# A change to a kernel

A Trainium2 kernel in Tile. Each change is traced through the code before it is run; then its result is given, and at the end why.

## The inputs

From the reference program:

~~~python
kernel_name = 'mk_gnn_resnorm_d2_gnn_r8_1fa59f'
~~~

The reference program's inputs, by name, type and shape:

~~~text
x: float32 [6250, 128]
src: int32 [100000]
dst: int32 [100000]
edge_attr_128: float32 [100000, 128]
edge_weight: float32 [100000]
L0_gnn_W1: float32 [128, 128]
L0_gnn_b1: float32 [128]
L0_gnn_W2: float32 [128, 128]
L0_gnn_b2: float32 [128]
L1_gnn_fc_w: float32 [128, 128]
L1_gnn_fc_r_w: float32 [128, 128]
L1_gnn_attn_w: float32 [1, 384]
L1_gnn_loop_w: float32 [128, 128]
~~~

## The kernel

This version passes the check below. Parts that the changes do not touch are left out, as marked.

~~~python
from contextlib import ExitStack
import concourse.bass as bass
import concourse.tile as tile
from concourse import mybir
from concourse.bass import ds
from concourse.masks import make_identity
from concourse._compat import with_exitstack
F32 = mybir.dt.float32
BF16 = mybir.dt.bfloat16
I32 = mybir.dt.int32
AF = mybir.ActivationFunctionType
OP = mybir.AluOpType
AX = mybir.AxisListType
DVE = mybir.EngineType.DVE
PSUM = bass.MemoryType.PSUM
DRAM = bass.MemoryType.DRAM
P = 128
# ... lines 18 to 21 left out
TC = 16
CC = P * TC
NL = CC // P
WC = 144
# ... lines 26 to 30 left out
TE = 4
# ... lines 32 to 34 left out
def gnn_kernel(ctx, tc, x, src, dst, ea, ew, W1, b1, W2, b2, fcw, fcrw, attn, loopw, out):
    nc = tc.nc
    N, D = x.shape
    E = src.shape[0]
    assert D == P
    NB = -(-N // P)
    NP = max(N + WC, NB * P)
# ... lines 42 to 47 left out
    CF, crem = divmod(E, CC)
    assert crem % TC == 0 and CC <= 2 * crem
    NC = CF + 1
    assert 9 <= NC <= 64
    batches, c0 = [], 0
# ... lines 53 to 56 left out
    NT = len(batches)
    GP = N // P // 4
    BP = 4 * GP
    HB = BP // 2
    G = GP + GS
    F = 5
    GE, NBE = G + G % 2, NB + NB % 2
    NF = GE * F + GS
# ... lines 65 to 74 left out
    const = ctx.enter_context(tc.tile_pool(name="const", bufs=1))
# ... lines 76 to 79 left out
    dram = ctx.enter_context(tc.tile_pool(name="dram", bufs=1, space=DRAM))
    keep = ctx.enter_context(tc.tile_pool(name="keep", bufs=1))
# ... lines 82 to 84 left out
    zd = dram.tile([N, D], F32, name="zd")
# ... lines 86 to 99 left out
    WJ = WC + J
    iota_i = ed.tile([P, WJ], I32, name="iota_i")
    nc.gpsimd.iota(iota_i, pattern=[[1, WJ]], base=0, channel_multiplier=0)
    iota = const.tile([P, WJ], F32, name="iota")
# ... lines 104 to 118 left out
    nc.gpsimd.iota(iotap_i, pattern=[[0, 2]], base=0, channel_multiplier=1)
# ... lines 120 to 130 left out
    before = const.tile([P, P], F32, name="before")
    behind = const.tile([P, P], F32, name="behind")
# ... lines 133 to 148 left out
    wfrT = const.tile([P, D], F32, name="wfrT")
# ... lines 150 to 162 left out
    place = keep.tile([P, NL // 8, NC], F32, name="place")
# ... lines 164 to 166 left out
    blks = keep.tile([P, NC, NL], BF16, name="blks")
    dots = keep.tile([P, NC, TC], F32, name="dots")
    asr = keep.tile([P, NC * NL + 2], F32, name="asr")
    same = keep.tile([P, NT, P + 1], BF16, name="same")
# ... lines 171 to 176 left out
    def load_rows(eng, to, of, spread=True):
# ... lines 178 to 188 left out
    def store_blocks(eng, table, of, b0, n):
        b1_ = min(b0 + n, NB)
        full = min(b1_, NB - 1)
# ... lines 192 to 195 left out
    def load_blocks(to, of):
        full = (NB - 1) * P
# ... lines 198 to 205 left out
    def twice(of):
        return of[..., None].to_broadcast([*of.shape, 2])
    def equal_to(out, of, n, row=iotab):
        row = row[:, :n].rearrange("p (h d) -> p h d", d=2)
        some = [P, of.shape[1], n // 2, 2]
# ... lines 211 to 213 left out
        some = [P, TC, k, GE // 2, 2]
# ... lines 215 to 217 left out
    def parts(to, of, eng, copy=nc.vector.tensor_copy):
# ... lines 219 to 226 left out
    def load_some(eng, to, of, b0, n):
        full = min(b0 + n, NB - 1)
# ... lines 229 to 232 left out
    def transpose_blocks(pool, to, of, first=0, count=NB):
# ... lines 234 to 254 left out
        ps = ps_pool.tile([NB, P], F32, name="mm")
# ... lines 256 to 262 left out
        at = slice(b0 * P, b0 * P + row.shape[-1])
# ... lines 264 to 269 left out
        at = slice(b0 * P, min((b0 + n) * P, N))
        nc.vector.tensor_scalar(acc[:, at], acc[:, at], cols[:, 0:1], 0.0, op0=OP.add, op1=OP.max)
    def scaled(acc, pool):
        rows = [by_dinv(acc, b0, 4, pool) for b0 in range(0, NB, 4)]
# ... lines 274 to 282 left out
    def dinv_row(b0, n, pool, bufs=2):
# ... lines 284 to 286 left out
        nc.sync.dma_start(row[:, :w], flat[None, b0 * P : b0 * P + w].to_broadcast([P, w]))
        return row[:, :w]
    def table_of(inT, w, table, hot, acc, pool, wp, beside=None):
        nc.vector.memset(acc[:, N:], 0.0)
        dinv_rows = {}
        def row_ahead(b0):
            if b0 < NB:
                dinv_rows[b0] = dinv_row(b0, 4, wp, 4 if hot is not None else 2)
        for k in range(0, 12 if hot is not None else 4, 4):
            row_ahead(k)
        for b0 in range(0, NB, 4):
            some = blocks[b0 : b0 + 4]
            n = sum(nb for _, nb in some)
            at = slice(b0 * P, b0 * P + n)
            row = dinv_rows.pop(b0)
            row_ahead(b0 + (12 if hot is not None else 4))
# ... lines 303 to 307 left out
            st = wp.tile([P, 4, D], F32, name="rows", bufs=3)
            if beside:
                for b, nb in some:
                    nc.scalar.activation(st[:nb, b - b0, :], ps[:nb, b - b0, :], AF.Copy, scale=dinv[:nb, b : b + 1])
            else:
                for p, k in whole(some, b0):
                    of = slice(b0 + k.start, b0 + k.stop)
                    nc.vector.tensor_tensor(st[:p, k, :], ps[:p, k, :],
                                            dinv[:p, of, None].to_broadcast([p, k.stop - k.start, D]), op=OP.mult)
            store_blocks(nc.sync, table, st, b0, 4)
            if hot is not None and b0 < BP:
                split_parts(hot[:, b0 : b0 + 4], st, wp)
            nc.vector.tensor_mul(acc[:, at], psT[:, :n], row)
            if beside:
                beside()
# ... lines 323 to 341 left out
    def whole(some, b0):
        n = sum(nb == P for _, nb in some)
        return [(P, slice(0, n))] * (n > 0) + [(some[-1][1], slice(n, n + 1))] * (n < len(some))
    def x1_of(acc, b0, n, xp, pool, to_hot):
        some = blocks[b0 : b0 + n]
        w = sum(nb for _, nb in some)
        at = slice(b0 * P, b0 * P + w)
        xt = xp.tile([P, 4, D], F32, name="xt")
        load_some(nc.sync, xt, x, b0, n)
        scale = by_dinv(acc, b0, n, xp)
        next(scale)
        yield
        next(scale, None)
        nc.scalar.activation(acc[:, at], acc[:, at], AF.Sigmoid, bias=cols[:, 1:2])
        yield
        ps = pool.tile([P, 4, D], F32, name="mm")
# ... lines 358 to 362 left out
        yield from normed(xt, some, b0, xp)
        store_blocks(nc.sync, x1d, xt, b0, n)
        yield
        x1T = xp.tile([P, 512], F32, name="x1T")
        ps = pool.tile([P, 512], F32, name="mm")
        for b, nb in some:
            nc.tensor.transpose(ps[:, (b - b0) * P : (b - b0) * P + nb], xt[:nb, b - b0, :], ident[:nb, :nb])
        nc.scalar.copy(x1T[:, :w], ps[:, :w])
        yield
        st = xp.tile([P, 4, D], F32, name="zrows")
        for k0 in range(0, len(some), 2):
# ... lines 374 to 376 left out
                k = b - b0 - k0
                nc.tensor.matmul(ps[:nb, k, :], x1T[:, (b - b0) * P : (b - b0) * P + nb], wfT, start=True, stop=True)
            for p, k in whole(two, b0 + k0):
                to = slice(k0 + k.start, k0 + k.stop)
                nc.scalar.copy(st[:p, to, :], ps[:p, k, :D])
                nc.vector.tensor_copy(asd[:p, b0 + to.start : b0 + to.stop, :], ps[:p, k, D:])
        store_blocks(nc.sync, zd, st, b0, n)
        yield
        ps = pool.tile([P, 512], F32, name="mm")
        nc.tensor.matmul(ps[:, :w], wfl, x1T[:, :w], start=True, stop=True)
        nc.scalar.copy(acc[:, at], ps[:, :w])
        if to_hot and b0 < BP:
            m = min(n, BP - b0)
            part = xp.tile([P, 4, 3, D], BF16, name="part", bufs=1)
            nc.scalar.copy(part[:, :m, 0, :], st[:, :m])
            yield
            left = xp.tile([P, 4, D], F32, name="low")[:, :m]
            nc.vector.tensor_sub(left, st[:, :m], part[:, :m, 0, :])
            nc.vector.tensor_copy(part[:, :m, 1, :], left)
            nc.vector.tensor_sub(part[:, :m, 2, :], left, part[:, :m, 1, :])
            nc.sync.dma_start(hz[:, b0 : b0 + m], part[:, :m])
    def out_of(sum_x, sum_r, b0, n, xp, pool, tag):
        some = blocks[b0 : b0 + n]
        fin = xp.tile([P, 4, D], F32, name="fin", bufs=1)
        load_some(nc.sync, fin, x1d, b0, n)
        yield
        agg = pool.tile([P, 4, D], F32, name="agg", tag=tag)
        for b, nb in some:
            of = slice(b * P, b * P + nb)
            if sum_r is not None:
                nc.tensor.matmul(agg[:nb, b - b0, :], sum_r[:, of], wfrT, start=True, stop=False)
            nc.tensor.matmul(agg[:nb, b - b0, :], sum_x[:, of], ident, start=sum_r is None, stop=True)
        for p, k in whole(some, b0):
            nc.vector.scalar_tensor_tensor(fin[:p, k, :], agg[:p, k, :], 0.0, fin[:p, k, :], op0=OP.max, op1=OP.add)
        yield
        yield from normed(fin, some, b0, xp)
        store_blocks(nc.sync, out, fin, b0, n)
    class Pieces:
        def __init__(self, start):
            self.ahead = [(min((b0 + n) * P, N), start(b0, n)) for b0, n in groups]
            self.at = None
            next(self.ahead[0][1])
        def go(self, low, steps):
            while steps > 0:
                if self.at is None:
                    if not self.ahead or self.ahead[0][0] > low:
                        return
                    self.at = self.ahead.pop(0)[1]
                    if self.ahead:
                        next(self.ahead[0][1])
                if next(self.at, self) is self:
                    self.at = None
                steps -= 1
        def finish(self):
            left = [self.at] * (self.at is not None) + [piece for _, piece in self.ahead]
            self.at, self.ahead = None, []
            while left:
                left = [piece for piece in left if next(piece, self) is not self]
    def pick(c, mask, hot, ps_g, wp, gots=4):
        rows = []
        for g0 in range(0, GP, 4):
            n = min(4, GP - g0)
            ps = ps_g.tile([P, 4, D], F32, name="g")
            for g in range(n):
                for k in range(3):
                    for q in range(4):
                        picked = nc.tensor.matmul(ps[32 * q : 32 * q + 32, g, :],
                                         mask[:, (g0 + g) * P + 32 * q : (g0 + g) * P + 32 * q + 32],
                                         hot[:, 4 * (g0 + g) + q, k, :], start=k == 0, stop=k == 2)
            got = wp.tile([P, 4, D], F32, name="got", bufs=gots)
            for g in range(n):
                nc.scalar.activation(got[:, g, :], ps[:, g, :], AF.Copy, scale=swt[:, c, g0 + g : g0 + g + 1])
            rows += [got[:, g, :] for g in range(n)]
            if g0 + 8 <= GP:
                most = picked
        return rows, most, picked
    def bring(c, table, wp, fars, behind=None):
        rows = []
        for g in range(GS):
            got = wp.tile([P, D], F32, name="far", bufs=fars)
            brought = nc.gpsimd.indirect_dma_start(
                out=got, out_offset=None, in_=table[:, :],
                in_offset=bass.IndirectOffsetOnAxis(ap=sidx[:, c, g : g + 1], axis=0))
            if behind is not None:
                tc.add_manual_dep(brought.ins, behind.ins.name,
                                  mybir.DependencyInfo(mybir.DependencyClass.Sync, mybir.DependencyReason.DATA),
                                  reason="rows by DMA beside the sums behind it")
            rows.append(got)
        return rows
    def sum_masks(c, wp, halved=True, nears=2):
        NEAR = GP * WC
        wm = wp.tile([P, NEAR + FARS], F32, name="wm")
        fb = wp.tile([P, FARS], BF16, name="fb", bufs=nears)
        if halved:
            wb = wp.tile([P, NEAR], BF16, name="wb", bufs=nears)
            equal_to(wb.rearrange("p (g w) -> p g w", w=WC), sdst[:, c, :GP], WC, iota1)
            half = GP // 2 * WC
            for n0 in (0, half):
                nc.scalar.copy(wm[:, n0 : n0 + half], wb[:, n0 : n0 + half])
        else:
            nc.vector.tensor_tensor(wm[:, :NEAR].rearrange("p (g w) -> p g w", w=WC),
                                    iota[:, None, 1 : WC + 1].to_broadcast([P, GP, WC]),
                                    sdst[:, c, :GP, 0:1].to_broadcast([P, GP, WC]), op=OP.is_equal)
        masks_ = [(0, wm[:, g * WC : g * WC + WC]) for g in range(GP)]
        if c < CF:
            some = [P, GS, FW // 2, 2]
            nc.vector.tensor_tensor(fb.rearrange("p (g h d) -> p g h d", g=GS, d=2),
                                    fiota.rearrange("p g (h d) -> p g h d", d=2),
                                    sdst[:, c, GP:, None, :].to_broadcast(some), op=OP.is_equal)
        at = 0
        for g, (n0, w) in enumerate(far_parts[c]):
            m, b = wm[:, NEAR + at : NEAR + at + w], fb[:, at : at + w]
            if c >= CF:
                nc.vector.tensor_tensor(b, iota[:, 1 + n0 : 1 + n0 + w],
                                        sdst[:, c, GP + g, 0:1].to_broadcast([P, w]), op=OP.is_equal)
            nc.scalar.activation(m, b, AF.Copy, scale=swt[:, c, GP + g : GP + g + 1])
            masks_.append((n0, m))
            at += w
        return masks_
    def scatter(held, ps_w):
        rows, wm = held
        ps = ps_w.tile([P, WC], F32, name="win")
        for g, (row, (n0, m)) in enumerate(zip(rows, wm)):
            done = nc.tensor.matmul(ps[:, n0 : n0 + m.shape[-1]], row, m, start=g == 0, stop=g == len(rows) - 1)
            if g == 0:
                begun = done
        return ps, begun
    def add_in(acc, c, sums):
        ps, _ = sums
        at = cbase_of(c)
        nc.vector.tensor_add(acc[:, ds(at, WC)], acc[:, ds(at, WC)], ps)
# ... lines 508 to 513 left out
    with tc.tile_pool(name="prep", bufs=1) as prep, tc.tile_pool(name="ps_p", bufs=3, space=PSUM) as ps_mm, \
            tc.tile_pool(name="ps_s", bufs=2, space=PSUM) as ps_sm:
        dst_i = prep.tile([NC, CC], I32, name="dst_i")
# ... lines 517 to 527 left out
        for to, of in ((w1, W1), (w2, W2), (wf, fcw), (wfr, fcrw), (wl, loopw)):
# ... lines 529 to 619 left out
        ps = ps_mm.tile([P, 4, D], F32, name="mm")
# ... lines 621 to 630 left out
    hot_pool = hotp.enter_context(tc.tile_pool(name="hot", bufs=1))
    deg3 = hot_pool.tile([P, NP], F32, name="deg3", tag="hot")[0:3, :]
    acc1 = accp1.tile([P, NP], F32, name="acc1", tag="A")
    BATCH = 7
    sorts, c0 = [], 0
# ... lines 636 to 641 left out
    sp = sorting.enter_context(tc.tile_pool(name="sort", bufs=2))
# ... lines 643 to 654 left out
    def plan_batch(at, c0, n):
        cs = range(c0, c0 + n)
        some = slice(c0, c0 + n)
        of = {}
# ... lines 659 to 674 left out
        def add_up(c):
            oh, a2, a4, a8 = of.pop(("count", c))
            ps = ps_r.tile([P, 2, 512], F32, name="r")
            for h in range(2):
                ks = slice(h * HB, h * HB + HB)
                full = ps[:, h, : HB * TC].rearrange("p (k t) -> p k t", t=TC)
# ... lines 681 to 722 left out
            of["slots"] = sp.tile([P, BATCH, NF], F32, name="slots")
# ... lines 724 to 726 left out
        def spread_edges(c):
            rec2 = of.pop(("rec2", c))
            ohm = sp.tile([P, TC, P], BF16, name="ohm")
# ... lines 730 to 732 left out
            put = sp.tile([P, TC, NF + NF % 2], BF16, name="put")
# ... lines 734 to 737 left out
        def gather_slots(c):
            ohm, put = of.pop(("put", c))
# ... lines 740 to 743 left out
        def keep_slots():
            slots = of["slots"]
            field = slots[:, :n, : GE * F].rearrange("p c (f g) -> p c f g", f=F)[:, :, :, :G]
            of["sr"] = sr = sp.tile([P, BATCH * GP], BF16, name="sr")
# ... lines 748 to 755 left out
            nc.tensor.matmul(ps[: n * GP, :], of.pop("sr")[:, : n * GP], identb, start=True, stop=True)
# ... lines 757 to 778 left out
    at = 0
    for c0, n in sorts:
        at = plan_batch(at, c0, n)
    done = [0]
# ... lines 783 to 799 left out
    with tc.tile_pool(name="xs0", bufs=1) as xp, tc.tile_pool(name="ps_d", bufs=2, space=PSUM) as ps_mm, \
            tc.tile_pool(name="ps_dw", bufs=2, space=PSUM) as ps_w, tc.tile_pool(name="ps_dd", bufs=1, space=PSUM) as ps_dd:
# ... lines 802 to 809 left out
        with tc.high_priority():
            for c0 in range(0, NC, 7):
                n = min(7, NC - c0)
                ms = xp.tile([P, 7, WJ], BF16, name="dm", bufs=2)
# ... lines 814 to 817 left out
                    ps = ps_w.tile([3, WC], F32, name="win")
# ... lines 819 to 833 left out
    hot = hot_pool.tile([P, BP, 3, D], BF16, name="hot", tag="hot")
    with tc.tile_pool(name="tab1", bufs=1) as xp, tc.tile_pool(name="ps_t1", bufs=5, space=PSUM) as ps_mm:
        table_of(acc1, w1, g1, hot, acc1, ps_mm, xp, lambda: sort_to(min(done[0] + 1, len(plan))))
    TL = TC - TE
    def dots_of(et, c0, n, ts):
        some = [(P, c0, min(n, CF - c0))] * (c0 < CF) + [(crem // TC, CF, 1)] * (c0 + n > CF)
        for p, c, m in some:
            part = et[:p, c - c0 : c - c0 + m]
# ... lines 842 to 851 left out
    def early_dots(pool):
        ets, late = {}, slice(TL, TC)
        def load(c):
            if c < NC:
                ets[c] = pool.tile([P, 1, TE, D], F32, name="ee")
# ... lines 857 to 865 left out
    with tc.tile_pool(name="conv", bufs=2) as wp, tc.tile_pool(name="ps_g", bufs=3, space=PSUM) as ps_g, \
            tc.tile_pool(name="ps_w", bufs=2, space=PSUM) as ps_w:
# ... lines 868 to 872 left out
        pieces = Pieces(lambda b0, n: layer1_of(acc1, b0, n, wp))
        held, win = None, None
        with tc.manual_schedule():
            for c in range(NC):
                to = steps_now(c)
                sort_to(done[0] + (to - done[0]) // 3)
                rows, _, picked = pick(c, mask, hot, ps_g, wp, 6)
# ... lines 880 to 886 left out
                if held is not None:
                    win = scatter(held, ps_w)
                held = rows, wm
# ... lines 890 to 898 left out
    acc2 = leftB.enter_context(tc.tile_pool(name="accp2", bufs=1)).tile([P, NP], F32, name="acc2")
    first = ctx.enter_context(ExitStack())
    edge_rows = ctx.enter_context(ExitStack())
    kp = first.enter_context(tc.tile_pool(name="slots2", bufs=3))
    slots_of = {}
    def load_mask(c):
        if c < NC:
            slots_of[c] = kp.tile([P, GP * P], BF16, name="mask")
            nc.sync.dma_start(slots_of[c], masks[c])
    load_mask(0)
    load_mask(1)
    ap_ = edge_rows.enter_context(tc.tile_pool(name="arp", bufs=2))
    ets = {}
    def load_chunk(c):
        if c < NC:
            ets[c] = ap_.tile([P, 1, TL, D], F32, name="et")
            load_edges(ets[c], c, 1, slice(0, TL))
    load_chunk(0)
    with tc.tile_pool(name="tab2", bufs=2) as wp, tc.tile_pool(name="ps_t", bufs=6, space=PSUM) as ps_mm:
        table_of(acc1, w2, g2, hot, acc2, ps_mm, wp)
        for _ in ahead:
# ... lines 920 to 923 left out
    with tc.tile_pool(name="conv2", bufs=2) as wp, tc.tile_pool(name="rows2", bufs=1) as rp, tc.tile_pool(name="x1p", bufs=2) as xp, \
            tc.tile_pool(name="ps_g2", bufs=4, space=PSUM) as ps_g, \
            tc.tile_pool(name="ps_w2", bufs=2, space=PSUM) as ps_w, tc.tile_pool(name="ps_m2", bufs=2, space=PSUM) as ps_mm:
        def row_work():
            h_i = rp.tile([P, NT, P + 2], I32, name="h_i", tag="i")
            nc.vector.memset(h_i, -1)
            for b, (c0, n) in enumerate(batches):
                at = lambda r: (c0 * NL + r - 1) * P - 1
                rows = [r for r in range(n * NL + 2) if at(r) >= 0 and at(r) + P + 2 <= E]
# ... lines 933 to 958 left out
            nc.vector.tensor_reduce(odd[:NC, 0:1], falls[:, : CC - 1], AX.X, OP.max)
# ... lines 960 to 971 left out
            nc.vector.tensor_tensor(dp, dp, off[:, :, None].to_broadcast([NC, NL // 2, 2 * P]), op=OP.subtract)
            offc = rp.tile([NC, NL // 2], F32, name="offc")
            nc.vector.tensor_tensor(offc, off, off[:, 0:1].to_broadcast([NC, NL // 2]), op=OP.subtract)
            yield
            nc.vector.tensor_reduce(odd[:NC, 2:3], d_f, AX.X, OP.max)
            nc.vector.tensor_scalar(odd[:NC, 2:3], odd[:NC, 2:3], float(WS), None, op0=OP.is_ge)
            yield
            by_partition(ps_mm, lambda t, ps: nc.scalar.copy(rels[:, :, t], ps), lambda t: ds_[:, t, :])
            ps = ps_mm.tile([P, NL // 8, 64], F32, name="mm")
            for s in range(NL // 2):
                q = s % 4
                nc.tensor.matmul(ps[WS * q : WS * q + WS, s // 4, :NC], offc[:, s : s + 1].to_broadcast([NC, WS]),
                                 ident[:NC, :NC], start=True, stop=True)
            nc.vector.tensor_scalar(place, ps[:, :, :NC], iotaq, None, op0=OP.add)
            yield
            s_i = rp.tile([NC, CC], I32, name="s_i", tag="i")
# ... lines 988 to 990 left out
            s_b = rp.tile([NC, CC], BF16, name="s_b", tag="b")
# ... lines 992 to 994 left out
            s_j = rp.tile([NC, CC], I32, name="s_j", tag="i")
# ... lines 996 to 1000 left out
            by_partition(ps_mm, lambda t, ps: nc.scalar.copy(blks[:, :, t], ps), lambda t: ds_[:, t, :])
        rows_of = row_work()
        nc.gpsimd.memset(asd, 0.0)
        pieces = Pieces(lambda b0, n: x1_of(acc2, b0, n, xp, ps_mm, True))
        held = None
        with tc.manual_schedule():
            far = bring(0, g2, wp, 15)
            for c in range(NC):
                ready = lows[max(c - 1, 0)]
                load_mask(c + 2)
                load_chunk(c + 1)
                rows, most, _ = pick(c, slots_of.pop(c), hot, ps_g, wp, 6)
                rows += far
                if c + 1 < NC:
                    far = bring(c + 1, g2, wp, 15, most)
                if held is not None:
                    win = scatter(held, ps_w)
                new = rows, sum_masks(c, wp, halved=False)
                pieces.go(ready, 1)
                dots_of(ets.pop(c), c, 1, slice(0, TL))
                next(rows_of, None)
                pieces.go(ready, 1)
                if held is not None:
                    add_in(acc2, c - 1, win)
                held = new
            for _ in rows_of:
                pass
            load_mask(0)
            load_mask(1)
            add_in(acc2, NC - 1, scatter(held, ps_w))
            pieces.finish()
# ... lines 1032 to 1036 left out
    with tc.tile_pool(name="look", bufs=2) as lp, tc.tile_pool(name="conv3", bufs=2) as wp, \
            tc.tile_pool(name="mov", bufs=2) as mp, tc.tile_pool(name="outp", bufs=2) as xp, \
            tc.tile_pool(name="ps_g3", bufs=3, space=PSUM) as ps_g, tc.tile_pool(name="ps_w3", bufs=1, space=PSUM) as ps_w, \
            tc.tile_pool(name="ps_r3", bufs=1, space=PSUM) as ps_r, tc.tile_pool(name="ps_k3", bufs=1, space=PSUM) as ps_k, \
            tc.tile_pool(name="ps_c3", bufs=2, space=PSUM) as ps_c:
        MB = max(n for _, n in batches)
        zero = lp.tile([1, P], F32, name="zero", bufs=1)
# ... lines 1044 to 1046 left out
        a_d = lp.tile([P, 3, J, NB], BF16, name="a_d", bufs=1)
        for j in range(J):
            ps = ps_c.tile([P, 3, NB], F32, name="rec")
            nc.tensor.matmul(ps, wide[:, P + j : 2 * P + j], adp[:, 1, :, :NB], start=True, stop=j == 0)
            if j:
                nc.tensor.matmul(ps, wide[:, j : P + j], adp[:, 1, :, 1:], start=False, stop=True)
            nc.scalar.copy(a_d[:, :, j, :], ps)
        rks = {}
        HC, AHEAD = CC // 2, 4
        def sources(i):
            if i < 2 * NC:
                rks[i] = lp.tile([P, HC], BF16, name="rk", bufs=AHEAD + 2)
                nc.sync.dma_start(rks[i], srow[i // 2, None, i % 2 * HC : (i % 2 + 1) * HC].to_broadcast([P, HC]))
        def span(b):
            c0, n = batches[b]
            return c0 + (b > 0), min(c0 + n, NC - 1)
        fours = [(c, min(4, c1 + 1 - c)) for c0, c1 in map(span, range(NT)) for c in range(c0, c1 + 1, 4)]
        dks = {}
        def load_ends():
            if fours:
                c0, n = fours.pop(0)
                dks[c0] = lp.tile([P, 4 * P], BF16, name="dk")
                nc.sync.dma_start(dks[c0][:, : n * P],
                                  drow[c0 : c0 + n, :].rearrange("(o c) p -> o (c p)", o=1).to_broadcast([P, n * P]))
# ... lines 1071 to 1083 stand in the diff
            one = lp.tile([P, 2, TC, J], F32, name="one", bufs=1)
            nc.vector.tensor_tensor(got[:, :n], ps[:, :n], oh5[:, c0 : c0 + n, None, :].to_broadcast([P, n, J, NK]), op=OP.mult)
            nc.vector.tensor_reduce(near[:, :n, :], got[:, :n], AX.X, OP.add)
            for c in range(0, n, 2):
                m = min(2, n - c)
                two, some = slice(c, c + m), [P, m, TC, J]
                nc.vector.tensor_tensor(one[:, :m], iotab[:, None, None, :J].to_broadcast(some),
                                        dlb[:, c0 + c : c0 + c + m, :, None].to_broadcast(some), op=OP.is_equal)
                nc.vector.tensor_tensor(one[:, :m], one[:, :m], near[:, two, None, :].to_broadcast(some), op=OP.mult)
# ... lines 1093 to 1125 stand in the diff
            bias_ = lp.tile([P, P], F32, name="bias", bufs=1)
            sm_ = lp.tile([P, 4], F32, name="sm")
            e, part, full, bias, sm = (t[:R] for t in (e_, part_, full_, bias_, sm_))
            first, go, end = same[:R, b, :P], same[:R, b, 1:], last[:R, b, :]
            nc.vector.tensor_add(e, ps[:R, :], ad[:R, :])
            nc.vector.scalar_tensor_tensor(e, e, SLOPE, e, op0=OP.mult, op1=OP.max)
            def moved(k, of, way):
                ps = ps_c.tile([P, 1], F32, name="rec")
                nc.tensor.matmul(ps[:R], way[:R, :R], of, start=True, stop=True)
                return ps
            def took(k, ps):
                nc.vector.tensor_copy(sm[:, k : k + 1], ps[:R])
# ... lines 1138 to 1175 stand in the diff
        def all_ends(b):
            if b < NT:
                c0, c1 = span(b)
                for c in range(c0, c1 + 1, 4):
                    yield from ends(c, min(4, c1 + 1 - c))
        def scores():
            yield from all_ends(0)
            for b in range(NT):
                c0, c1 = span(b)
# ... lines 1185 to 1208 stand in the diff
            equal_to(ohg, pg[:, c], GE)
            put = mp.tile([P, TC, 3 * GE], BF16, name="put", bufs=1)
# ... lines 1211 to 1220 stand in the diff
                return
            k = min(NL, -(-(E - c * CC) // P))
            full = k if c < CF else crem // P
            features[c] = ets = []
            for s0 in range(0, k, NL // 2):
                et = mp.tile([P, NL // 2, D], F32, name="et", bufs=4)
                e0, m = c * CC + s0 * P, min(max(full - s0, 0), NL // 2)
                if m:
                    nc.sync.dma_start(et[:, :m, :], ea[e0 : e0 + m * P, :].rearrange("(s p) f -> p s f", p=P))
# ... lines 1230 to 1245 stand in the diff
                    for q in range(4):
                        s = 8 * g + 2 * q + half
                        if s < k:
                            p = P if s < full else crem % P
                            nc.tensor.matmul(ps[WS * q : WS * q + WS, g, :], ms[:p, s, :], ets[g][:p, s % 8, :], start=half == 0,
                                             stop=half == 1 or s + 1 == k)
            sw = mp.tile([P, NL // 8, D], F32, name="sw")
            ng, rest = divmod((k + 1) // 2, 4)
            if ng:
                nc.scalar.copy(sw[:, :ng, :], ps[:, :ng, :])
# ... lines 1256 to 1265 stand in the diff
            sr = mp.tile([P, WC], F32, name="sr")
            nc.scalar.copy(sr, ps)
# ... lines 1268 to 1308 stand in the diff
    SG = max(k for k in range(1, P + 1) if E % k == 0)
    with tc.tile_pool(name="slow", bufs=1) as sl, tc.tile_pool(name="ps_o", bufs=2, space=PSUM) as ps_mm, \
            tc.tile_pool(name="ps_y2", bufs=1, space=PSUM) as ps_m2:
        off = sl.tile([P, NC, GS], F32, name="off")
        wide_ = sl.tile([P, NC, GS], F32, name="wide_")
        for k, cs in enumerate((slice(0, CF), slice(CF, NC))):
            some = [P, cs.stop - cs.start, GS]
            nc.vector.tensor_tensor(off[:, cs, :], sdst[:, cs, GP:, 0], fpart[:, k, 0, None, :].to_broadcast(some), op=OP.subtract)
            nc.vector.tensor_tensor(wide_[:, cs, :], off[:, cs, :], fpart[:, k, 1, None, :].to_broadcast(some), op=OP.is_ge)
        nc.vector.scalar_tensor_tensor(off, off, 0.0, wide_, op0=OP.is_lt, op1=OP.max)
        nc.vector.scalar_tensor_tensor(off, sdst[:, :, GP:, 0], 0.0, off, op0=OP.is_gt, op1=OP.mult)
        nc.vector.tensor_reduce(odd[:, 4:5], off.rearrange("p c g -> p (c g)"), AX.X, OP.max)
        nc.vector.tensor_reduce(odd[:, 6:7], spilled, AX.X, OP.max)
        nc.vector.tensor_scalar(odd[:, 6:7], odd[:, 6:7], float(GS * P), None, op0=OP.is_gt)
        nc.vector.tensor_reduce(odd[:, 7:8], odd[:, 0:7], AX.X, OP.max)
        ps = ps_mm.tile([1, P], F32, name="mm")
        nc.tensor.transpose(ps, odd[:, 7:8], ident)
        any_ = sl.tile([1, 1], F32, name="any_")
        nc.vector.tensor_reduce(any_, ps, AX.X, OP.max)
        nc.vector.tensor_copy(slow_r, any_)
# ... lines 1329 to 1333 left out
        def over_edges(table, acc):
            with tc.For_i(0, E, SG) as e:
                d_i = column(dst, e, I32, "d_i")
                w_e = column(ew, e, F32, "w_e")
                if table is None:
                    rows = ones
                else:
                    s_i = column(src, e, I32, "s_i")
                    rows = sl.tile([SG, D], F32, name="erows")
                    nc.gpsimd.indirect_dma_start(out=rows, out_offset=None, in_=table[:, :],
# ... lines 1344 to 1346 left out
                with tc.For_i(0, NB * P, P) as at:
                    m = sl.tile([SG, P], F32, name="m")
                    nc.vector.tensor_scalar(m, iota[:SG, :P], d_f[:, 0:1], w_e[:, 0:1], op0=OP.is_equal, op1=OP.mult)
                    ps = ps_mm.tile([P, P], F32, name="mm")
                    nc.tensor.matmul(ps, rows[:SG, :], m, start=True, stop=True)
                    nc.vector.tensor_add(acc[:, ds(at, P)], acc[:, ds(at, P)], ps)
                    nc.vector.tensor_scalar_sub(d_f, d_f, float(P))
        def scores(e, with_max):
            d_i = sl.tile([SG, 1], I32, name="d_i")
            s_i = sl.tile([SG, 1], I32, name="s_i")
            nc.sync.dma_start(d_i, dst[ds(e, SG)].rearrange("(e o) -> e o", o=1))
            nc.sync.dma_start(s_i, src[ds(e, SG)].rearrange("(e o) -> e o", o=1))
            two = sl.tile([SG, 2, 2], F32, name="two")
            for k, i in enumerate((s_i, d_i)):
                nc.gpsimd.indirect_dma_start(out=two[:, k, :], out_offset=None, in_=asd_d[:, :],
                                             in_offset=bass.IndirectOffsetOnAxis(ap=i, axis=0))
            er = sl.tile([SG, D], F32, name="er")
            nc.sync.dma_start(er, ea[ds(e, SG), :])
            pr = sl.tile([SG, D], F32, name="pr")
            nc.vector.tensor_mul(pr, er, ar_row[:SG, :])
            sc = sl.tile([SG, 1], F32, name="sc")
            nc.vector.tensor_reduce(sc, pr, AX.X, OP.add)
            nc.vector.tensor_add(sc, sc, two[:, 0, 0:1])
            nc.vector.tensor_add(sc, sc, two[:, 1, 1:2])
            nc.vector.scalar_tensor_tensor(sc, sc, SLOPE, sc, op0=OP.mult, op1=OP.max)
            d_f = sl.tile([SG, 1], F32, name="d_f")
            nc.vector.tensor_copy(d_f, d_i)
            if not with_max:
                return d_f, None, er, sc
            top = sl.tile([SG, 1], F32, name="top")
            nc.gpsimd.indirect_dma_start(out=top, out_offset=None, in_=md[:, :],
                                         in_offset=bass.IndirectOffsetOnAxis(ap=d_i, axis=0))
            nc.vector.tensor_sub(sc, sc, top)
            nc.scalar.activation(sc, sc, AF.Exp)
            zr = sl.tile([SG, D], F32, name="zr")
            nc.gpsimd.indirect_dma_start(out=zr, out_offset=None, in_=zd[:, :],
                                         in_offset=bass.IndirectOffsetOnAxis(ap=s_i, axis=0))
            return d_f, zr, er, sc
        with tc.If(slow > 0):
# ... lines 1386 to 1410 left out
            for b0 in range(0, NB, 4):
                for _ in x1_of(own, b0, 4, sl, ps_mm, False):
# ... lines 1413 to 1416 left out
            with tc.For_i(0, E, SG) as e:
                d_f, _, _, sc = scores(e, False)
                with tc.For_i(0, NB, 1) as b:
                    m = sl.tile([SG, 2, P], F32, name="m2")
                    nc.vector.tensor_scalar(m[:, 0, :], iota[:SG, :P], d_f[:, 0:1], sc[:, 0:1], op0=OP.is_equal, op1=OP.mult)
# ... lines 1422 to 1453 left out
def kernel(**inputs):
# ... lines 1455 to 1459 left out
    for name in _INS:
        a = _np.ascontiguousarray(inputs[name])
        arrays[f"in_{name}_dram"] = a
        args.append(nc.dram_tensor(f"in_{name}_dram", a.shape, mybir.dt.from_np(a.dtype), kind="ExternalInput").ap())
# ... lines 1464 to 1468 left out
~~~

## The check

Each version is built for the chip and then run in the instruction-level simulator with its race detector on. The run must end, and the outputs must be finite and agree with the reference within bounds. A version can fail by a data race, a semaphore race, a deadlock, NaN or inf, wrong values, a read of memory that it has not written, or a refusal by the build. The simulator fills memory that was never written with NaN and refuses most reads of bytes that still belong to an earlier tile. Tile gives a tile its slot at its first write; tiles of one tag take their slots in the order in which the code first writes them, while other ready work may be reordered; a deadlock over slots is found when the kernel is built.

## Change 1, to the kernel above

~~~diff
--- before.py
+++ after.py
@@ -1071,13 +1071,13 @@
         def ends(c0, n):
             dk = dks.pop(c0)
             nc.vector.tensor_scalar(dk[:, : n * P], dk[:, : n * P], iotap, None, op0=OP.is_equal)
+            yield
             ps = ps_c.tile([P, 4, J, NK], F32, name="rec")
             for c in range(n):
                 lo = blos[c0 + c]
                 for k in range(3):
                     nc.tensor.matmul(ps[:, c], dk[:, c * P : (c + 1) * P], a_d[:, k, :, lo : lo + NK], start=k == 0, stop=k == 2)
             load_ends()
-            yield
             got = lp.tile([P, 4, J, NK], F32, name="got", bufs=1)
             near = lp.tile([P, 4, J], F32, name="near", bufs=1)
             adg = lp.tile([P, 4, TC], F32, name="adg")
@@ -1093,33 +1093,45 @@
                 nc.vector.tensor_reduce(adg[:, two], one[:, :m], AX.X, OP.add)
             nc.vector.tensor_add(adg[:, :n], dots[:, c0 : c0 + n, :], adg[:, :n])
             nc.sync.dma_start(adgd[P + c0 * CC : P + (c0 + n) * CC].rearrange("(c p t) -> p c t", p=P, t=TC), adg[:, :n])
-        def starts(c):
-            for h in range(2):
-                of = slice(h * NL // 2, (h + 1) * NL // 2)
-                sources(2 * c + h + AHEAD)
-                mk = rks.pop(2 * c + h)
+            yield
+        hits, looked = {}, []
+        def look_ahead(i):
+            if i < 2 * NC:
+                mk = rks.pop(i)
                 nc.vector.tensor_scalar(mk, mk, iotap, None, op0=OP.is_equal)
                 ohb = lp.tile([P, NL // 2, NBE], BF16, name="ohb")
                 blk2 = lp.tile([P, NL // 2, 2], BF16, name="blk2")
-                nc.scalar.copy(blk2, twice(blks[:, c, of]))
+                nc.scalar.copy(blk2, twice(blks[:, i // 2, i % 2 * NL // 2 : (i % 2 + 1) * NL // 2]))
                 equal_to(ohb, blk2, NBE)
+                hits[i] = mk, ohb
+        def look_back():
+            for i, ps, ohb in looked:
+                sel = lp.tile([P, NL // 2, NB], F32, name="sel")
+                nc.vector.tensor_mul(sel, ps, ohb[:, :, :NB])
+                nc.vector.tensor_reduce(asr[:, 1 + i * NL // 2 : 1 + (i + 1) * NL // 2], sel, AX.X, OP.add)
+            looked.clear()
+        def starts(c):
+            for i in (2 * c, 2 * c + 1):
+                sources(i + AHEAD)
+                look_back()
+                mk, ohb = hits.pop(i)
                 ps = ps_k.tile([P, NL // 2, NB], F32, name="k")
                 for s in range(NL // 2):
                     for k in range(3):
                         nc.tensor.matmul(ps[:, s, :], mk[:, s * P : (s + 1) * P], adp[:, 0, k, :NB], start=k == 0, stop=k == 2)
+                looked.append((i, ps, ohb))
+                look_ahead(i + 1)
                 yield
-                sel = lp.tile([P, NL // 2, NB], F32, name="sel")
-                nc.vector.tensor_mul(sel, ps, ohb[:, :, :NB])
-                nc.vector.tensor_reduce(asr[:, 1 + c * NL + of.start : 1 + c * NL + of.stop], sel, AX.X, OP.add)
         ready = {}
         def softmax(b):
             c0, n = batches[b]
             R = n * NL + 2
+            look_back()
             ad = lp.tile([P, P], F32, name="ad", bufs=1)
             nc.sync.dma_start(ad[:R, :], adgd[c0 * CC : c0 * CC + R * P].rearrange("(r j) -> r j", j=P))
+            yield
             ps = ps_c.tile([P, P], F32, name="rec")
             nc.tensor.transpose(ps[:R, :], asr[:, c0 * NL : c0 * NL + R], ident)
-            yield
             e_ = lp.tile([P, P], F32, name="e", bufs=1)
             part_ = lp.tile([P, P], F32, name="part", bufs=1)
             full_ = lp.tile([P, P], F32, name="full", bufs=1)
@@ -1138,38 +1150,35 @@
             def spread(of, k):
                 nc.vector.tensor_tensor(of, of, end, op=OP.mult)
                 nc.vector.tensor_tensor_scan(full[:, ::-1], go[:, ::-1], of[:, ::-1], 0.0, op0=OP.mult, op1=OP.add)
-                ps = moved(k, full[:, 0:1], behind)
                 yield
-                took(k, ps)
+                took(k, moved(k, full[:, 0:1], behind))
                 nc.vector.tensor_tensor_scan(full[:, ::-1], go[:, ::-1], of[:, ::-1], sm[:, k : k + 1], op0=OP.mult, op1=OP.add)
             nc.vector.tensor_scalar(bias, first, 1.0, BIG, op0=OP.subtract, op1=OP.mult)
             nc.vector.tensor_tensor_scan(part, bias, e, -BIG, op0=OP.add, op1=OP.max)
-            ps = moved(0, part[:, P - 1 :], before)
-            yield
-            took(0, ps)
+            yield
+            took(0, moved(0, part[:, P - 1 :], before))
             nc.vector.tensor_tensor_scan(part, bias, e, sm[:, 0:1], op0=OP.add, op1=OP.max)
             yield from spread(part, 1)
             nc.vector.tensor_sub(e, e, full)
             nc.scalar.activation(e, e, AF.Exp)
             yield
             nc.vector.tensor_tensor_scan(part, first, e, 0.0, op0=OP.mult, op1=OP.add)
-            ps = moved(2, part[:, P - 1 :], before)
-            yield
-            took(2, ps)
+            yield
+            took(2, moved(2, part[:, P - 1 :], before))
             nc.vector.tensor_tensor_scan(part, first, e, sm[:, 2:3], op0=OP.mult, op1=OP.add)
             yield from spread(part, 3)
             nc.vector.tensor_scalar_max(full, full, 1.0)
             nc.vector.reciprocal(full, full)
             nc.vector.tensor_mul(e, e, full)
             nc.sync.dma_start(shd[c0 * CC : (c0 + n) * CC].rearrange("(r j) -> r j", j=P), e_[1 : R - 1, :])
+            yield
             ps = ps_c.tile([P, P], F32, name="rec")
             nc.tensor.transpose(ps[:, :R], e, ident[:R, :R])
             al = lp.tile([P, MB, TC], F32, name="al", bufs=1)
             nc.sync.dma_start(al[:, :n, :], shd[c0 * CC : (c0 + n) * CC].rearrange("(c p t) -> p c t", p=P, t=TC))
-            yield
-            yield
             aw = lp.tile([P, MB * NL], F32, name="aw")
             nc.scalar.copy(aw[:, : n * NL], ps[:, 1 : R - 1])
+            yield
             al3 = lp.tile([P, MB, TC, 3], BF16, name="al3")
             parts(lambda k: al3[:, :n, :, k], al[:, :n, :], nc.vector)
             ready[b] = al3, aw.rearrange("p (c s) -> p c s", s=NL)
@@ -1185,24 +1194,30 @@
                 for c in range(c0, c1 + 1):
                     yield from starts(c)
                 rest = softmax(b)
-                next(rest)
-                yield
-                yield from all_ends(b + 1)
+                if b:
+                    next(rest)
+                    yield
+                    yield from all_ends(b + 1)
                 yield from rest
                 yield
-        with tc.high_priority():
-            for i in range(AHEAD):
-                sources(i)
-            for _ in range(2):
-                load_ends()
-            steps = scores()
-            next(steps)
+                if b == 0:
+                    yield from all_ends(1)
+        def steps_for(b):
+            c0, c1 = span(b)
+            fours_ = lambda b: -(-(span(b)[1] + 1 - span(b)[0]) // 4) if b < NT else 0
+            return 2 * (c1 + 1 - c0) + 9 + 2 * (fours_(b + 1) + (b == 1) * fours_(1))
+        for i in range(AHEAD):
+            sources(i)
+        for _ in range(2):
+            load_ends()
+        look_ahead(0)
+        steps = scores()
         for b0 in range(0, BP, GP):
             nc.scalar.dma_start(hot[:, b0 : b0 + GP], hz[:, b0 : b0 + GP])
         def deal(count):
             for _ in range(count):
                 next(steps, None)
-        def shares(c, al3, i):
+        def share_masks(c, al3, i):
             ohm = mp.tile([P, TC, P], BF16, name="ohm", bufs=1)
             equal_to(ohm, pm[:, c], P)
             ohg = mp.tile([P, TC, GE], BF16, name="ohg", bufs=1)
@@ -1211,10 +1226,13 @@
             al2 = mp.tile([P, TC, 3, 2], BF16, name="al2")
             nc.scalar.copy(al2, twice(al3[:, i]))
             spread_out(put, ohg, al2, 3)
+            return ohm, put
+        def share_sums(c, ohm, put):
             ps = ps_c.tile([P, 3, GE], F32, name="rec")
             for t in range(TC):
-                nc.tensor.matmul(ps, ohm[:, t, :], put[:, t, :], start=t == 0, stop=t == TC - 1)
+                done = nc.tensor.matmul(ps, ohm[:, t, :], put[:, t, :], start=t == 0, stop=t == TC - 1)
             nc.vector.tensor_reduce(swt[:, c, :], ps[:, :, :G].rearrange("p k g -> p g k"), AX.X, OP.add)
+            return done
         features = {}
         def load_features(c):
             if c == NC:
@@ -1230,16 +1248,21 @@
                 if s0 <= full < min(k, s0 + NL // 2):
                     nc.sync.dma_start(et[: crem % P, m, :], ea[e0 + m * P : E, :])
                 ets.append(et)
-        def edge_sums(c, aw, i):
-            k = min(NL, -(-(E - c * CC) // P))
-            full = k if c < CF else crem // P
-            ets = features.pop(c)
+        def edge_masks(c, aw, i):
             ms = mp.tile([P, NL, WS], F32, name="ms", bufs=1)
             mb = mp.tile([P, NL, WS], BF16, name="mb", bufs=1)
             rel2 = mp.tile([P, NL, 2], BF16, name="rel2")
             nc.scalar.copy(rel2, twice(rels[:, c]))
             equal_to(mb, rel2, WS)
             nc.vector.tensor_mul(ms, mb, aw[:, i, :, None].to_broadcast([P, NL, WS]))
+            pl = mp.tile([P, NL // 8, WC], F32, name="pl", bufs=1)
+            nc.vector.tensor_tensor(pl, iota[:, None, :WC].to_broadcast([P, NL // 8, WC]),
+                                    place[:, :, c : c + 1].to_broadcast([P, NL // 8, WC]), op=OP.is_equal)
+            return ms, pl
+        def edge_sums(c, ms):
+            k = min(NL, -(-(E - c * CC) // P))
+            full = k if c < CF else crem // P
+            ets = features.pop(c)
             ps = ps_r.tile([P, NL // 8, D], F32, name="r")
             for g in range(NL // 8):
                 for half in range(2):
@@ -1256,10 +1279,7 @@
             if rest:
                 nc.scalar.copy(sw[: WS * rest, ng, :], ps[: WS * rest, ng, :])
             return sw, [P] * ng + ([WS * rest] if rest else [])
-        def in_place(c, sw, sizes):
-            pl = mp.tile([P, NL // 8, WC], F32, name="pl", bufs=1)
-            nc.vector.tensor_tensor(pl, iota[:, None, :WC].to_broadcast([P, NL // 8, WC]),
-                                    place[:, :, c : c + 1].to_broadcast([P, NL // 8, WC]), op=OP.is_equal)
+        def in_place(pl, sw, sizes):
             ps = ps_c.tile([P, WC], F32, name="rec")
             for g, p in enumerate(sizes):
                 nc.tensor.matmul(ps, sw[:p, g, :], pl[:p, g, :], start=g == 0, stop=g == len(sizes) - 1)
@@ -1268,41 +1288,51 @@
             return sr
         pieces = Pieces(lambda b0, n: out_of(acc2, None, b0, n, xp, ps_c, "rec"))
         held = None
-        load_features(0)
-        for b, (c0, n) in enumerate(batches):
+        batch_of = [b for b, (_, n) in enumerate(batches) for _ in range(n)]
+        def share_of(c):
+            b = batch_of[c]
             while b not in ready:
                 deal(1)
-            al3, aw = ready[b]
-            more = 2 * (batches[b + 1][1] + 1) + 12 if b + 1 < NT else 0
-            done, points = 0, 0
-            for c in range(c0, c0 + n):
+            return share_masks(c, ready[b][0], c - batches[b][0])
+        with tc.manual_schedule():
+            load_features(0)
+            shared = share_of(0)
+            behind_ = share_sums(0, *shared)
+            for c in range(NC):
+                b = batch_of[c]
+                c0, n = batches[b]
+                if c == c0:
+                    more, done, points = steps_for(b + 1) if b + 1 < NT else 0, 0, 0
                 def beside():
                     nonlocal done, points
                     points += 1
                     to = min(more, -(-more * points // (4 * max(n - 1, 1))))
                     deal(to - done)
                     done = to
-                shares(c, al3, c - c0)
+                load_mask(c + 2)
+                load_features(c + 1)
+                ms, pl = edge_masks(c, ready[b][1], c - c0)
+                sums = sum_masks(c, wp)
                 beside()
-                load_mask(c + 2)
-                rows, _, _ = pick(c, slots_of.pop(c), hot, ps_g, wp)
-                edges_ = edge_sums(c, aw, c - c0)
-                load_features(c + 1)
-                beside()
-                sums = sum_masks(c, wp)
-                win = None
+                far = bring(c, zd, wp, 11, behind_)
                 if held is not None:
                     win = scatter(held, ps_w)
-                rows += bring(c, zd, wp, 11, win and win[1])
-                new = [*rows, wfrT], [*sums, (0, in_place(c, *edges_))]
+                edges_ = edge_sums(c, ms)
+                if c + 1 < NC:
+                    shared = share_of(c + 1)
                 beside()
+                sr = in_place(pl, *edges_)
+                rows, _, _ = pick(c, slots_of.pop(c), hot, ps_g, wp)
                 if held is not None:
                     add_in(acc2, c - 1, win)
-                held = new
+                beside()
                 pieces.go(lows[c], 1)
                 beside()
-        add_in(acc2, NC - 1, scatter(held, ps_w))
-        pieces.finish()
+                if c + 1 < NC:
+                    behind_ = share_sums(c + 1, *shared)
+                held = [*rows, *far, wfrT], [*sums, (0, sr)]
+            add_in(acc2, NC - 1, scatter(held, ps_w))
+            pieces.finish()
     first.close()
     leftB.close()
     hotp.close()
~~~

### Trace

1. Hunks in order.
   - `ends`: the `yield` moves above the `rec` PSUM tile, and a second one is added at its end.
   - `starts`: split into `look_ahead` (tags `rk`, `ohb`, `blk2`), matmuls into `k` (one bank), and `look_back` (tag `sel`, writes `asr`).
   - `softmax`: calls `look_back()`. Its yields no longer fall between a `rec` write and its read.
   - `scores`: `all_ends(1)` runs after softmax 0. `steps_for` is new and `tc.high_priority()` is gone.
   - `shares` becomes `share_masks`/`share_sums` (`ohm`, `ohg`, `put`, `al2`, `rec`, `swt`).
   - `edge_sums` gives its masks, and `in_place` its `pl`, to `edge_masks` (`ms`, `mb`, `rel2`, `pl`). `in_place` takes `pl`.
   - The main loop is reordered. It, `add_in` and `pieces.finish()` now stand under `with tc.manual_schedule():`.

2. `look_ahead` indices. NL = 2048/128 = 16. For i = 5, the slice `i % 2 * NL // 2` gives 8:16 of chunk 2. `asr` columns 1+40:1+48 equal the old 1+32+8:1+32+16. For i = 0 both forms give 1:9. The last, i = 2·NC-1, calls `look_ahead(2*NC)`, which `if i < 2 * NC` stops.

3. Are `rk`, `ohb` and `k` slots enough?
   - `rk` has 6. Sources 0..3 are loaded, then trip 0 adds 4 and trip 1 adds 5 while 0 is finished, so five or six are in use.
   - `ohb` has 2. `look_back()` reads i-1 before `look_ahead(i + 1)` writes, so i and i+1 are live.
   - `k` has one bank, and `look_back()` stands above the next `ps_k.tile`.
   - The last half chunk of a span is read by the `look_back()` in `softmax`, before the `asr` transpose. These close.

4. Does `ends` come before the `adgd` read? Softmax 1 needs `all_ends(1)`, which the tail `if b == 0:` runs before b = 1 starts. Softmax b ≥ 2 has `all_ends(b + 1)` from the trip before. `dk` has 2 slots, and `load_ends()` follows the matmuls that read the oldest. Ordered.

5. Step count. Softmax yields once after `ad`, before took 0, in spread 1, after Exp, before took 2, in spread 3, after `shd` and after `aw`: 8. One more follows `rest`, giving the 9 of `steps_for`. With n ≥ 2, 4(n-1) calls of `beside` finish `more` before the last chunk's `share_of`. For n = 1 the loop in `share_of` deals beyond `done`. That only runs the generator early, since batch b's `aw` and `al3` reads are already traced.

6. Main loop slots, at a middle trip c.
   - `et` has 4: `load_features(c + 1)` comes before `edge_sums(c)`, so 2+2.
   - `mask` has 3: c, c+1, c+2.
   - `wm` has 2: c-1 held, c new.
   - `far` has 11: `bring(c)` now precedes `scatter(held)`, so 2·GS are live. GS is defined in a left-out line, but conv2 holds three sets (held, current, c+1) in 15 slots under manual schedule, hence GS ≤ 5 and 10 ≤ 11.
   - `ms`, `pl`, `ohm` and `put` have one slot each. Each is consumed before its next write: `share_sums(c + 1)` comes before the next `share_of`, and `in_place` before the next `edge_masks`.

7. New names and values. `swt[:, c]` is written by `share_sums(c)` at the end of trip c-1, before `sum_masks(c)` and `pick(c)` read it. `behind_` is a matmul traced before `bring(c)`, so that Sync edge points backwards. `win` is read only where `held is not None`, after `scatter`. `more, done, points = ...` parses as three values. PSUM is 3+1+1+1+2 = 8 banks, as before.

8. `Pieces` under manual schedule: can it take slots in trace order? In `out_of`, `fin = xp.tile([P, 4, D], F32, name="fin", bufs=1)` is followed at once by `load_some(nc.sync, fin, x1d, b0, n)` and a `yield`.
   - `__init__` does `next(self.ahead[0][1])`: piece 0's load writes `fin` and takes the only slot.
   - The first `go` past the low mark does `self.at = self.ahead.pop(0)[1]`, then `if self.ahead: next(self.ahead[0][1])`. Piece 1's load writes a second `fin`.
   - Only after that does `next(self.at, self)` run piece 0's matmuls and `scalar_tensor_tensor(fin...)`, with `normed` and `store_blocks(nc.sync, out, fin, ...)` later still.

9. Does something free slot 0 first? Piece 0's last reader is its store, traced after piece 1's load and on the same sync queue. In trace order the load waits for a release that comes after it. Before the change this loop was not under `manual_schedule`, so the scheduler could leave the load waiting and run piece 0's ready work; that is why `bufs=1` passed. The diff leaves `bufs=1` alone.

10. Do the other manual loops share this pattern? `x1_of` writes `xt` before its first `yield` with `xp` = `x1p`, bufs=2: exactly the current piece plus the one ahead. So conv2 is legal in fixed order, while `outp` has bufs=2 overridden to 1. `groups` is in a left-out line. `fin` holds 4 blocks, and `out_of` must cover NB blocks; with NB above 4 there are at least two pieces. `finish()` meets the same order if no `go` passed a mark earlier.

11. Weighing. Scores, masks, indices and banks hold. The fault is the second `fin` written while the first waits for later instructions, with one slot and the order fixed. It does not depend on timing and would be met when the kernel is built. The remaining doubt is how strictly `manual_schedule` keeps order. The forecast is a slot deadlock.

Verdict before the run: it deadlocks (chance of passing: 13 in 100).

### Result

The version deadlocked.

~~~text
DeadlockException: Deadlock detected!
Tile fin_30326 (needed by I-30327, InstDMACopy from kernel.py::230) is waiting for a slot of tag 'fin' (without tag= or offset=, a tile's tag is its name) of pool 'outp' (bufs=1); all of that tag's slots are held by fin_27258.
If the tiles on a line above must be live at the same time, raise bufs= for their tag or give some of them another tag.
  line 1495, in kernel: with tile.TileContext(nc) as tc:
~~~

## Trying a fix

Steps 8 and 9 found this fault: fin_30326, first written by DMA I-30327, is the next piece's early load, and fin_27258 holds the only 'fin' slot of 'outp'. The printed finish() also steps all remaining pieces in turn, so it repeats the slip. The repair delays each load until its predecessor ends.

~~~diff
--- before.py
+++ after.py
@@ -398,7 +398,7 @@
     def out_of(sum_x, sum_r, b0, n, xp, pool, tag):
         some = blocks[b0 : b0 + n]
+        yield
         fin = xp.tile([P, 4, D], F32, name="fin", bufs=1)
         load_some(nc.sync, fin, x1d, b0, n)
-        yield
         agg = pool.tile([P, 4, D], F32, name="agg", tag=tag)
         for b, nb in some:
@@ -432,5 +432,6 @@
             self.at, self.ahead = None, []
             while left:
-                left = [piece for piece in left if next(piece, self) is not self]
+                if next(left[0], self) is self:
+                    left.pop(0)
     def pick(c, mask, hot, ps_g, wp, gots=4):
         rows = []
~~~

The step that runs ahead now stops before fin is written, and finish() ends one piece before it enters the next, so one slot suffices in fixed order. Step counts stay equal and no SBUF or PSUM is added. finish() also serves the earlier loops, where fewer pieces now stay live. The remaining risk is a second slot conflict in the reordered main loop, or a fault that needs the run itself to show. A pass is more likely than not. Chance of passing: 75 in 100.

The patched version passed the check.

The run confirms that one `fin` slot suffices in the fixed order; the patched version was not run on a chip. The patch cures the fault. It gives up issuing the next piece's load early, which one slot does not allow in fixed order. It also gives up the interleaving in `finish()` wherever `Pieces` is used, which is more order than the two-slot `xt` of `x1_of` is shown to need; `layer1_of` stands in left-out lines. The `finish()` hunk was not tested alone. The message does not say whether the waiting load was traced in `go()` or in `finish()`.

## Why change 1 failed

The rule, from the message and the printed rules: a second tile of a tag needs a free slot at its first write, and the tile's own `bufs=1` left tag `fin` one. In fixed order a write cannot wait for readers traced behind it on the same engine, as piece 0's store is here on the sync queue. Before the change this loop stood outside `with tc.manual_schedule():`, so ready work of the current piece could run past the waiting load and free the slot.

On a chip. The build stops while the instructions are being ordered, so no program exists and nothing reaches a chip.

The trace in hindsight. Steps 8 and 9 decided it, and both hold. Step 10 set the case against `x1_of`, whose `xt` has two slots. Recounted: 3+1+1+1+2 = 8 PSUM banks, 8+1 = 9 yields, 2·GS at most 10 against 11 `far` slots. Step 6 took GS from conv2's slots and step 10 left `groups` open, since both lines are left out. Step 6 never counted the four `got` slots of `pick`. Step 10 called conv2 legal from the current piece and the one ahead, which covers `go()` only: it did not follow the turns of `finish()` over three or more pieces left, where a third `xt` would need a slot. That the version before the change passed is what shows conv2 to be free of this. The result settles step 11's doubt about how strictly `manual_schedule` keeps order, and that there are at least two pieces. The patched version passed with every `bufs=` unchanged, so the check found no second fault behind this one.

To carry over. When a loop is moved under manual scheduling, find each generator or prefetch that writes the next tile of a tag before the current one's last reader is traced, and check that the tile's own `bufs=`, which overrides the pool's, covers both; where it does not, raise `bufs=` if there is room, or move the write behind that reader.
